# A change to a kernel

A Trainium2 kernel in raw Bass. Each change is traced through the code before it is run; then its result is given, and at the end why.

## The inputs

From the reference program:

~~~python
kernel_name = 'mk_recurrent_d2_jaxref_r8_1112e0'
~~~

The reference program's inputs, by name, type and shape:

~~~text
L0_attn_x: float32 [16, 256, 128]
L0_attn_W_qkv: float32 [384, 128]
L0_attn_W_out: float32 [128, 128]
L0_attn_b_out: float32 [128]
L0_ffn_gate_w: float32 [128, 8]
L0_ffn_w1: float32 [8, 128, 64]
L0_ffn_b1: float32 [8, 64]
L0_ffn_w2: float32 [8, 64, 128]
L0_ffn_b2: float32 [8, 128]
L1_attn_theta_K: float32 [128, 128]
L1_attn_theta_V: float32 [128, 128]
L1_attn_theta_Q: float32 [128, 128]
L1_attn_W0: float32 [128, 128]
L1_attn_b0: float32 [128]
L1_ffn_Wg: float32 [128, 8]
L1_ffn_W1: float32 [8, 128, 512]
L1_ffn_b1: float32 [8, 512]
L1_ffn_W2: float32 [8, 512, 128]
L1_ffn_b2: float32 [8, 128]
~~~

## The kernel

This version passes the check below. Parts that the changes do not touch are left out, as marked.

~~~python
from contextlib import ExitStack
import concourse.bass as bass
from concourse import mybir
F32 = mybir.dt.float32
BF16 = mybir.dt.bfloat16
I32 = mybir.dt.int32
U32 = mybir.dt.uint32
ALU = mybir.AluOpType
ACT = mybir.ActivationFunctionType
AX = mybir.AxisListType
P = 128
LN_EPS = 1e-5
# ... lines 13 to 26 left out
HALVES = 2
UNIT = HALVES * P
RING = 4
ROW = P + 2
COL_ID, COL_W = P, P + 1
CHOICES = 2
def two_block_kernel(nc, x, W_qkv, W_out, b_out, gate_w, w1_0, b1_0, w2_0, b2_0,
                     theta_K, theta_V, theta_Q, W0, b0, Wg, W1, b1, W2, b2, out):
    seqs, seq_len, D = x.shape
    E = gate_w.shape[1]
    HID0 = E * w1_0.shape[2]
    F = W1.shape[2]
    assert D == P and seq_len == 2 * P
    n_tiles = seqs * seq_len // P
    groups = n_tiles // TILES
    J0 = HID0 // P
# ... lines 43 to 56 stand in the diff
            return ctx.enter_context(nc.sbuf_tensor(name, shape, dt))
        def bank(name):
            return ctx.enter_context(nc.psum_tensor(name, [P, 512], F32))
        def sem(name):
            return ctx.enter_context(nc.semaphore(name))
        x_all = sb("x_all", [P, n_tiles, D])
        w1_all = sb("w1_all", [P, E, F])
        w2_all = sb("w2_all", [P, HT, D])
# ... lines 65 to 69 left out
        nat = sb("nat", [P, 8, P])
# ... lines 71 to 74 left out
        b2_all = sb("b2_all", [P, E, D])
# ... lines 76 to 85 left out
        b1T = sb("b1T", [P, HT + J0])
# ... lines 87 to 94 left out
        expert_of = sb("expert_of", [E, J0, P], BF16)
        before = sb("before", [P, P], BF16)
# ... lines 97 to 103 stand in the diff
        v4 = [sb(f"v4{b}", [P, TILES]) for b in range(2)]
        seed = [sb(f"seed{b}", [P, TILES], I32) for b in range(2)]
# ... lines 106 to 134 left out
        slot = [sb(f"slot_{i}", [P, CHOICES, TILES], U32) for i in range(2)]
        filled = sb("filled", [P, E])
        send = [[sb(f"send{i}_{c}", [P, TILES, ROW]) for c in range(CHOICES)] for i in range(2)]
        cnt_f = sb("cnt_f", [1, E])
# ... lines 139 to 145 stand in the diff
        nT = [sb(f"nT_{i}", [P, TILES, P]) for i in range(2)]
        qkT = [sb(f"qkT_{i}", [P, TILES, P]) for i in range(2)]
# ... lines 148 to 154 left out
        s1 = sb("s1", [P, n_tiles, D])
        ring = sb("ring", [P, RING, HALVES, ROW])
# ... lines 157 to 165 stand in the diff
        res_c = [w1_all[:, :, :].rearrange("p e (a d) -> p (e a) d", d=D), w2_all[:, :, :]]
        psA = [bank(f"psA{i}") for i in range(2)]
# ... lines 168 to 176 stand in the diff
        w_small = sem("w_small")
        w_l0 = sem("w_l0")
        w_l1 = sem("w_l1")
        consts = sem("consts")
        pool_order = sem("pool_order")
        prep_ps = sem("prep_ps")
        prep_sb = sem("prep_sb")
        prep_dve = sem("prep_dve")
        count_order = sem("count_order")
# ... lines 186 to 203 stand in the diff
            "kT_ps", "kT_ready", "qT_ps", "qT_ready", "n_ps", "n_ready", "qk_ps", "qk_ready",
            "cross_ps", "cross_ready", "res_ps", "res_ready",
            "qk_raw", "cross_raw", "res_raw", "s1_raw",
# ... lines 207 to 212 left out
            "u1_ps", "u1_ready", "res2_ps", "res2_ready", "u2_ps", "u2_ready", "o_ps",
            "s1_ready",
# ... lines 215 to 230 stand in the diff
        assert J0 == 4 and JOINS_C == 3 and LEVELS == 7
        PERIOD = (
            "C kT", "C landed", "C qT", "D half4", "A ln0", "B hid0 0", "C gram_q", "D join4",
            "A xt0", "C sel1", "C resid", "B hid0 1", "D half5", "C gram_n", "A lg0", "D join5",
            "B hid0 2", "A k", "C gram_x", "A sel0", "D turn", "B hid0 3", "C half1", "D half6",
# ... lines 236 to 242 stand in the diff
                    if stage in stages:
                        work(step, p - LAG[stage] if LAG[stage] else p, (par + LAG[stage]) % 2)
            period(0, 0, "A")
            period(1, 1, "AB")
            period(2, 0, "ABC")
            with eng.Fori(3, groups - 1, 2) as p:
                period(p, 1)
# ... lines 250 to 262 stand in the diff
            half = groups // 2
            sp.dma_start(x_all[:, 0:TILES, :], x_rows[:, 0:TILES, :]).then_inc(x_in[0], 16)
            for n, w in ((NAT_Q, W_qkv[0:D, :]), (NAT_K, W_qkv[D:2 * D, :]),
                         (NAT_V, W_qkv[2 * D:3 * D, :]), (NAT_OUT, W_out),
                         (NAT_TK, theta_K), (NAT_TV, theta_V), (NAT_TQ, theta_Q), (NAT_W0, W0)):
                sp.dma_start(nat[:, n, :], w).then_inc(w_small, 16)
            sp.dma_start(w1_l0[:, :, :], w1_0.rearrange("e d h -> d e h")).then_inc(w_l0, 16)
            sp.dma_start(w2_l0[:, :, :], w2_0.rearrange("e h d -> (e h) d")
                         .rearrange("(j p) d -> p j d", p=P)).then_inc(w_l0, 16)
            sp.dma_start(x_all[:, TILES:, :], x_rows[:, TILES:, :]).then_inc(x_in[1], 16)
# ... lines 273 to 302 stand in the diff
                    sp.dma_start(res_c[c][:, g * TILES:(g + 1) * TILES, :],
                                 results[at:at + GW, :].rearrange("(t p) d -> p t d", p=P)
                                 ).then_inc(res_in[g], 16)
            for g in range(groups):
                sp.wait_ge(S["x2_ready"], g + 1)
                sp.dma_start(out_rows[:, g * TILES:(g + 1) * TILES, :],
                             x_all[:, g * TILES:(g + 1) * TILES, :]).then_inc(S["x_out"], 16)
            sp.wait_ge(S["x_out"], 16 * groups)
        @block.gpsimd
        def _(pool):
            done = [0]
            def ordered(ins):
                ins.then_inc(pool_order, 1)
# ... lines 316 to 318 left out
            pool.affine_select(out=ident[:, :], in_=ident[:, :], compare_op=ALU.not_equal, fill=1.0,
                               base=0, pattern=[[-1, P]], channel_multiplier=1).then_inc(consts, 1)
            pool.memset(ones_row[:, :], 1.0)
            pool.memset(v0[:, :, D:D + 1], 1.0)
            for e in range(E):
                pool.memset(rank_w[:, :, e:e + 1], float(E - e))
            pool.memset(mask_x[:, 0::2, :], -RATE)
            pool.memset(mask_x[:, 1::2, :], 1.0)
            for e in range(E):
# ... lines 328 to 334 stand in the diff
            pool.memset(mask_q[:, :], 1.0)
            pool.memset(mask_lv[:, :, :], 0.0)
            ordered(pool.memset(expert_of[:, :, :], 0.0))
            pool.affine_select(out=mask_n[:, :], in_=mask_n[:, :], compare_op=ALU.is_gt, fill=0.0,
                               base=0, pattern=[[1, P]], channel_multiplier=-1)
            pool.affine_select(out=mask_q[:, :], in_=mask_q[:, :], compare_op=ALU.is_ge, fill=0.0,
# ... lines 341 to 349 stand in the diff
            for lv in range(LEVELS):
                b = 1 << lv
                odd = mask_lv[:, lv, :].rearrange("p (n a b) -> p n a b", a=2, b=b)[:, :, 1, :]
                ordered(pool.memset(odd, 1.0))
                ordered(pool.affine_select(out=odd, in_=odd, compare_op=ALU.is_ge, fill=0.0, base=0,
                                           pattern=[[-2 * b, P // (2 * b)], [0, b]],
                                           channel_multiplier=1))
                last = pool.affine_select(out=odd, in_=odd, compare_op=ALU.is_ge, fill=0.0,
                                          base=b - 1, pattern=[[2 * b, P // (2 * b)], [0, b]],
# ... lines 359 to 365 stand in the diff
                        wait_on(pool, n, g + 1)
                    pool.sem_inc(apart, 1)
                def four(m):
                    return m.unsqueeze(1).broadcast_to([P, TILES, P])
# ... lines 370 to 373 left out
                elif step == "landed" and not (isinstance(g, int) and g == 0):
                    pool.wait_ge(S["rows_sent"], g * GROUP_SENDS)
                    pool.sem_inc(S["rows_landed"], 1)
                elif step == "gram_q":
                    ready("qk_raw")
                    pool.tensor_tensor(qkT[par][:, :, :], raw[0][:, :, :], four(mask_q[:, :]),
                                       ALU.mult).then_inc(S["qk_ready"], 1)
                elif step == "gram_x":
                    ready("cross_raw")
                    pool.tensor_tensor(crossT[par][:, :, :], raw[1][:, :, :], mask_x[:, :, :],
                                       ALU.mult).then_inc(S["cross_ready"], 1)
                elif step == "resid":
                    ready("res_raw")
                    pool.tensor_tensor(res[par][:, :, :], res[par][:, :, :], four(cb0[:, :]),
                                       ALU.subtract).then_inc(S["res_ready"], 1)
                elif step == "rank":
                    ready("xn1_ready")
                    for c in range(CHOICES):
                        last = pool.tensor_copy(send[par][c][:, :, COL_ID:COL_ID + 1].bitcast(I32),
# ... lines 393 to 398 stand in the diff
                            pool.indirect_dma_start(
                                routed[:, :], bass.IndirectOffsetOnAxis(ap=slot[par][:, c, t:t + 1], axis=0),
                                send[par][c][:, t, :], None).then_inc(S["rows_sent"], 16)
                elif step == "att":
                    ready("s0_raw")
                    pool.tensor_tensor(s0[par][:, :, :], s0[par][:, :, :], four(bias_rows[:, 0, :]),
                                       ALU.add).then_inc(S["s0_ready"], 1)
                elif step == "out":
# ... lines 407 to 425 stand in the diff
                    pool.wait_ge(S["x2_ready"], g - 1)
                pool.wait_ge(S["s1_ready"], groups)
                pool.tensor_tensor(mix2[g % 2][:, :, :], s1[:, g * TILES:(g + 1) * TILES, :],
                                   res_c[0][:, g * TILES:(g + 1) * TILES, :],
                                   ALU.mult).then_inc(S["mix_ready"], 1)
# ... lines 431 to 442 left out
        def _(pe):
            mm = nc.tensor.matmul
            tr = nc.tensor.transpose
            pe.wait_ge(consts, 2)
# ... lines 447 to 454 left out
            mm(psB[0][:, 0:2 * D], ones_row[:, :], rows[:, :], start=True, stop=True).then_inc(prep_ps, 1)
# ... lines 456 to 459 left out
            mm(psB[1][:, 0:P], nat[:, NAT_V, :], woutT[:, :], start=True, stop=True)
            mm(psB[1][:, P:2 * P], nat[:, NAT_TK, :], w0T[:, :], start=True, stop=True)
# ... lines 462 to 467 stand in the diff
                def ready(name, per=1, k=1):
                    wait_on(pe, name, g * per + k)
                h, xT0, xT = g, xnT0[par], xnT1[par]
                if step == "xt0":
                    ready("xn0_ready")
                    wait_on(pe, "s0_raw", g)
# ... lines 474 to 493 left out
                elif step == "q":
                    ready("k0_ready")
                    mm(psA[0][:, :], wqT[:, :], xT0[:, :], start=True, stop=True).then_inc(S["q0_ps"], 1)
# ... lines 497 to 597 left out
                elif step.startswith("join"):
# ... lines 599 to 602 left out
                    if lv == JOINS_C + 1:
                        wait_on(pe, "s1_raw", g)
# ... lines 605 to 634 left out
                elif step == "out":
                    ready("u2_ready")
                    ready("qk_ready")
                    for t in range(TILES):
                        o = psD[1][:, col(t)]
                        mm(o, xT[:, col(t)], m_out[:, :], start=True, stop=False)
                        if t % 2:
# ... lines 642 to 672 stand in the diff
            f = nc.scalar.activation
# ... lines 674 to 680 left out
            f(b1T[:, :], psA[1][:, 3 * P:3 * P + HT + J0], ACT.Copy).then_inc(prep_sb, 1)
# ... lines 682 to 687 left out
            for n in range(2):
# ... lines 689 to 694 stand in the diff
                def ready(name, per=1, k=1):
                    wait_on(act, name, g * per + k)
                if step == "xt0":
                    ready("xt0_ps")
                    f(xnT0[par][:, :], psA[0][:, :], ACT.Copy).then_inc(S["xt0_ready"], 1)
                elif step == "v":
                    ready("v0_ps")
                    f(v0[:, :, 0:D], tiles(psA[1]), ACT.Copy).then_inc(S["v0_ready"], 1)
                elif step == "kv":
                    ready("kv0_ps")
                    f(kv0[:, :, :], psA[1][:, :].rearrange("p (s d) -> p s d", s=2)[:, :, 0:D + 1],
                      ACT.Copy).then_inc(S["kv0_ready"], 1)
# ... lines 707 to 711 left out
                elif step == "selT":
                    ready("selT_ps")
                    f(selT[par][:, :], psA[0][0:E, :], ACT.Copy)
                    f(selT_b[par][:, :], psA[0][0:E, :], ACT.Copy).then_inc(S["selTb_ready"], 1)
                elif step == "att":
# ... lines 717 to 720 left out
                    last.then_inc(S["s0_raw"], 1)
                elif step.startswith("hid0"):
                    j = int(step[4:])
                    ready("hid0_ps", J0, j + 1)
                    f(h0T[:, j, :], psB[0][:, :], ACT.Gelu,
                      bias=b1T[:, HT + j:HT + j + 1]).then_inc(S["gelu0_ready"], 1)
# ... lines 727 to 735 left out
                elif step == "xt1":
                    ready("xt1_ps")
                    f(xnT1[par][:, :], psB[1][:, :], ACT.Copy).then_inc(S["xt1_ready"], 1)
                elif step == "kT":
                    ready("kT_ps")
                    f(kT[:, :], psC[0][:, :], ACT.Copy).then_inc(S["kT_ready"], 1)
                elif step == "qT":
                    ready("qT_ps")
                    f(qT[:, :], psC[1][:, :], ACT.Copy).then_inc(S["qT_ready"], 1)
                elif step == "gram_q":
                    ready("one_ready")
                    ready("qk_ps")
                    f(raw[0][:, :, :], tiles(psC[1]), ACT.Copy, bias=1.0).then_inc(S["qk_raw"], 1)
                elif step == "gram_x":
                    ready("cross_ps")
                    f(raw[1][:, :, :], tiles(psC[0]), ACT.Copy, bias=1.0).then_inc(S["cross_raw"], 1)
                elif step == "resid":
                    ready("res_ps")
                    f(res[par][:, :, :], tiles(psC[1]), ACT.Copy).then_inc(S["res_raw"], 1)
                elif step.startswith("half"):
# ... lines 756 to 758 left out
                    f(pn[c][:, :, :], tiles((psC, psD)[c][0]), ACT.Copy).then_inc(S[f"p{lv}_ready"], 1)
# ... lines 760 to 768 left out
                elif step == "out":
                    ready("o_ps")
# ... lines 771 to 790 stand in the diff
                    act.wait_ge(S["x2_ready"], g - 1)
                f(th1[g % 2][:, :, :], res_c[0][:, g * TILES:(g + 1) * TILES, :], ACT.Tanh,
                  scale=0.5).then_inc(S["silu1_ready"], 1)
        @block.vector
# ... lines 795 to 800 stand in the diff
                    dve.wait_ge(S[s], value)
                dve.sem_inc(apart, 1)
            dve.wait_ge(prep_dve, 1)
            v.tensor_tensor(m_res[:, :], tvT[:, :], psB[1][:, P:2 * P], ALU.subtract).then_inc(prep_dve, 1)
            dve.wait_ge(prep_dve, 2)
            v.tensor_scalar(m_res[:, :], m_res[:, :], RATE, None, ALU.mult).then_inc(prep_sb, 1)
# ... lines 807 to 814 stand in the diff
                return ap.unsqueeze(2).broadcast_to([P, TILES, E])
            def layer_norm(b, h, link, to):
# ... lines 817 to 833 left out
                if b == 1:
                    wait_on(dve, "rows_landed", h - 1)
# ... lines 836 to 839 left out
            def shifted(b, ps, link, h):
                G = gates[b]
# ... lines 842 to 844 left out
                v.tensor_tensor(d, lg, bc(G["m4"][:, :]), ALU.subtract).then_inc(S[f"lg{b}_read"], 1)
                wait_on(dve, f"lg{b}_read", h + 1)
                v.tensor_scalar(d, d, EXP_FLOOR, None, ALU.max).then_inc(S[f"d{b}_ready"], 1)
            def two_largest(b, link, h):
                G = gates[b]
                d, tie, first, d2 = (G[n][:, :, :] for n in ("d_lg", "tie", "first", "d2"))
# ... lines 851 to 861 left out
            def softmax(b, link, h):
                G = gates[b]
# ... lines 864 to 871 left out
            def work(step, g, par):
# ... lines 873 to 891 left out
                elif step == "tok0":
                    softmax(0, in_a, g)
                    G = gates[0]
# ... lines 895 to 918 left out
                elif step == "mix0":
# ... lines 920 to 927 left out
                    v.scalar_tensor_tensor(xg, mix[:, :, :], 0.5, xg, ALU.mult,
                                           ALU.add).then_inc(S["x1_ready"], 1)
# ... lines 930 to 939 left out
                elif step == "pw1":
                    softmax(1, in_c, g)
                    G = gates[1]
# ... lines 943 to 950 left out
                    v.tensor_tensor(pw[:, :, :], ex, bc(m4), ALU.mult).then_inc(S["pw_ready"], 1)
                    ready("pw_ready")
                    v.tensor_tensor(pick[:, 0], G["first"][:, :, :], pw[:, :, :], ALU.mult)
# ... lines 954 to 956 left out
                elif step == "rank":
                    G = gates[1]
# ... lines 959 to 964 left out
                    v.tensor_tensor(pick[:, 2], G["first"][:, :, :], place[:, :, :], ALU.mult)
                    in_c(v.tensor_tensor(pick[:, 3], G["tie"][:, :, :], place[:, :, :], ALU.mult))
                    for c in range(CHOICES):
                        last = v.tensor_reduce(slot_f[:, c, :], pick[:, 2 + c], AX.X, ALU.add)
# ... lines 969 to 974 stand in the diff
                                           ALU.add, ALU.mult).then_inc(S["n_ready"], 1)
                    wait_apart(g + 1, "one_ready", "n_ready")
                    v.copy_predicated(xinvT[par][:, :, :], four(mask_lv[:, 0, :].bitcast(I32)),
# ... lines 978 to 990 left out
                elif step == "cross":
                    ready("res2_ps")
                    v.tensor_tensor(res2[:, :, :], tiles(psD[1])[:, 0:2, :], res[par][:, 1::2, :],
# ... lines 994 to 1045 stand in the diff
                dve.wait_ge(S["mix_ready"], g + 1)
                dve.wait_ge(S["silu1_ready"], g + 1)
                v.scalar_tensor_tensor(m, th1[g % 2][:, :, :], 1.0, m, ALU.add,
                                       ALU.mult).then_inc(count_order, 1)
                dve.wait_ge(count_order, counted[0] + g + 1)
                v.scalar_tensor_tensor(x_all[:, ts, :], m, 0.5, x_all[:, ts, :], ALU.mult,
                                       ALU.add).then_inc(S["x2_ready"], 1)
            for g in range(groups):
                ts = slice(g * TILES, (g + 1) * TILES)
                dve.wait_ge(res_in[g], 16 * CHOICES)
                v.tensor_tensor(res_c[0][:, ts, :], res_c[0][:, ts, :], res_c[1][:, ts, :],
                                ALU.add).then_inc(S["sum_ready"], 1)
# ... lines 1058 to 1083 left out
~~~

## The check

Each version is built for the chip and then run in the instruction-level simulator with its race detector on. The run must end, and the outputs must be finite and agree with the reference within bounds. A version can fail by a data race, a semaphore race, a deadlock, NaN or inf, wrong values, a read of memory that it has not written, or a refusal by the build. The simulator fills memory that was never written with NaN and refuses most reads of bytes that still belong to an earlier tile.

## Change 1, to the kernel above

~~~diff
--- before.py
+++ after.py
@@ -43,14 +43,15 @@
     JF = F // P
     HT = E * JF
     tokens = n_tiles * P
-    REGION = tokens + UNIT
+    REGION = tokens + 2 * UNIT
+    FILLINGS = 3
     GROUP_SENDS = 16 * CHOICES * TILES
     GW = TILES * P
     RATE = 2.0 * LR / D
     x_rows = x.rearrange("s (h p) d -> p (s h) d", p=P)
     out_rows = out.rearrange("s (h p) d -> p (s h) d", p=P)
     routed = nc.dram_tensor("routed", (E * REGION, ROW), F32, kind="Internal").ap()
-    results = nc.dram_tensor("results", (CHOICES * tokens + UNIT, D), F32, kind="Internal").ap()
+    results = nc.dram_tensor("results", (CHOICES * tokens + 2 * FILLINGS * UNIT, D), F32, kind="Internal").ap()
     ctx = ExitStack()
     with ctx:
         def sb(name, shape, dt=F32):
@@ -97,7 +98,7 @@
         ones_b = sb("ones_b", [P, P], BF16)
         region0 = sb("region0", [P, E])
         ids = sb("ids", [P, CHOICES, n_tiles], I32)
-        fill = sb("fill", [P, HALVES, ROW])
+        fill = sb("fill", [P, 2, HALVES, ROW])
         rank_w = sb("rank_w", [P, TILES, E])
         stats = [sb(f"stats{b}", [P, TILES, 6]) for b in range(2)]
         mv = [sb(f"mv{b}", [P, TILES, 2]) for b in range(2)]
@@ -139,7 +140,7 @@
         cnt_i = sb("cnt_i", [1, E], I32)
         units_i = sb("units_i", [1, E], I32)
         bound_f = sb("bound_f", [1, E + 1])
-        table = sb("table", [1, 2 * E + 1], I32)
+        table = sb("table", [1, 2 * E + 2], I32)
         kT = sb("kT", [P, GW])
         qT = sb("qT", [P, GW])
         raw = [sb(f"raw{i}", [P, TILES, P]) for i in range(2)]
@@ -157,9 +158,9 @@
         xu = sb("xu", [P, HALVES, D])
         xuT = sb("xuT", [P, UNIT])
         h1T = h0T[:, 0:JF, 0:UNIT]
-        yb = sb("yb", [P, HALVES, D])
-        yw = sb("yw", [P, HALVES, D])
-        y_to = sb("y_to", [P, HALVES], U32)
+        yw = nat[:, 0:2 * HALVES, :].rearrange("p (i a) d -> p i a d", i=2)
+        yb = nat[:, 2 * HALVES:3 * HALVES, :]
+        y_to = sb("y_to", [P, 2, HALVES], U32)
         y_wt = sb("y_wt", [P, HALVES])
         th1 = [hg0T[:, i, :].rearrange("p (t d) -> p t d", t=TILES) for i in range(2)]
         mix2 = [hg0T[:, 2 + i, :].rearrange("p (t d) -> p t d", t=TILES) for i in range(2)]
@@ -168,9 +169,9 @@
         psB = [bank(f"psB{i}") for i in range(2)]
         psC = [bank(f"psC{i}") for i in range(2)]
         psD = [bank(f"psD{i}") for i in range(2)]
-        psH = [*psA, *psB]
-        psX = psC[0]
-        psY = psC[1]
+        psH = psA
+        psX = psB[0]
+        psY = [psB[1], psC[0]]
         def tiles(ps):
             return ps[:, :].rearrange("p (t d) -> p t d", t=TILES)
         x_in = [sem(f"x_in{i}") for i in range(2)]
@@ -186,18 +187,21 @@
         apart = sem("apart")
         table_ready = sem("table_ready")
         fill_in = sem("fill_in")
+        prefilled = sem("prefilled")
+        ring_given = sem("ring_given")
+        all_landed = sem("all_landed")
         res_in = [sem(f"res_in{g}") for g in range(groups)]
         order = {st: sem(f"order_{st}") for st in "ABC"}
         S = {n: sem(n) for n in (
             "stats0_ready", "stats1_ready", "xn0_ready", "xt0_ps", "xt0_ready", "k0_ps", "k0_ready", "v0_ps", "v0_ready", "q0_ps",
             "q0_ready", "lg0_ps", "lg0_read", "d0_ready", "tanh0_ready", "sel0_ready", "sel_ready", "kv0_ps",
-            "kv0_ready", "att_ps", "z0_ready", "s0_raw", "s0_ready", "selT_ps", "selT_ready", "selTb_ready",
+            "kv0_ready", "att_ps", "z0_ready", "s0_raw", "s0_ready", "selT_ps", "selTb_ready",
             "hid0_ps",
             "gelu0_ready",
             "selb_ps",
             "hg0_ready",
             "y0_ps", "gg0_ready", "silu0_ready", "x1_ready", "xn1_ready", "xt1_ps", "xt1_ready",
-            "lg1_ps", "lg1_read", "sel1_ready", "d1_ready", "tanh1_ready", "pw_ready", "rank_ps", "rank_read",
+            "lg1_ps", "lg1_read", "sel1_ready", "d1_ready", "tanh1_ready", "pw_ready", "rank_ps",
             "slots_ready", "copy_sent",
             "rows_sent",
             "rows_landed",
@@ -215,16 +219,19 @@
             "unit_in",
             "ring_free",
             "xu_ready", "xuT_ps", "xuT_ready",
-            "hid_ps", "gelu_ready",
-            "y_ps",
+            "hid_ps",
+            "gelu_ready",
+            "h1_free",
             "yb_ready",
             "yw_ready",
-            "y_sent",
+            "y_sent0", "y_sent1",
             "y_landed",
             "sum_ready", "mix_ready", "silu1_ready", "x2_ready", "x_out",
         )}
         SEEDED = {"s0_raw": 1, "s1_raw": 1, "lg1_read": 1, f"xinvT{JOINS_C}_ready": 1,
-                  "rows_landed": 2}
+                  "rows_landed": 2,
+                  "yb_ready": 1, "y_landed": 2, "unit_in": 1, "ring_free": RING, "h1_free": JF,
+                  "gelu_ready": JF, "yw_ready": 1}
         def wait_on(eng, name, value):
             eng.wait_ge(S[name], value + SEEDED.get(name, 0))
         LAG = {"A": 0, "B": 1, "C": 2, "D": 3}
@@ -236,7 +243,17 @@
             "C pw1", "A q", "C join1", "D join6", "A tok0", "B y0", "C rank", "B mix0", "C half2",
             "D u1", "A v", "D cross", "C join2", "A kv", "D u2", "A selT", "D out", "B ln1",
             "C half3", "A att", "C join3", "B xt1", "B lg1")
-        def first_pass(eng, work):
+        CLOSE = (
+            "C kT", "C landed", "C sel1", "C qT", "D half4", "C gram_n", "C pw1", "D join4", "C gram_q",
+            "C rank", "D half5", "C resid", "C gram_x", "D join5", "C half1", "D turn", "C join1",
+            "D half6", "C half2", "D join6", "C join2", "D u1", "C half3", "D cross", "C join3",
+            "D u2", "D out", "E half4",
+            "U first", "U hid 0", "E join4", "U gelu 0", "U hid 1", "E half5", "U out 0", "E join5",
+            "U hid 2", "E turn", "U out 1", "E half6", "U hid 3", "E join6", "U out 2", "E u1",
+            "U hid 4", "E cross", "U out 3", "E u2", "U hid 5", "E out", "U out 4", "U hid 6",
+            "U out 5", "U hid 7", "U out 6")
+        assert E == 8
+        def first_pass(eng, work, unit_work):
             def period(p, par, stages="ABCD"):
                 for entry in PERIOD:
                     stage, step = entry.split(" ", 1)
@@ -250,13 +267,28 @@
                 period(p + 1, 0)
             period(groups - 1, 1)
             period(groups, 0, "BCD")
-            period(groups + 1, 1, "CD")
-            period(groups + 2, 0, "D")
-        MAX_UNITS = (CHOICES * tokens) // UNIT + E
+            for entry in CLOSE:
+                stage, step = entry.split(" ", 1)
+                if stage == "U":
+                    what, *k = step.split()
+                    unit_work(what, *map(int, k))
+                else:
+                    g = groups - 2 if stage == "D" else groups - 1
+                    work(step, g, g % 2)
+        MAX_UNITS = (CHOICES * tokens) // UNIT + 2 * E
         def unit_bounds(eng):
             eng.wait_ge(table_ready, 1)
-            return [eng.value_load(table[0:1, e:e + 1], min_val=0, max_val=MAX_UNITS)
+            return [eng.value_load(table[0:1, e:e + 1], min_val=E, max_val=MAX_UNITS)
                     for e in range(E + 1)]
+        def other_units(eng, hid, out):
+            bounds = unit_bounds(eng)
+            for e in range(E):
+                hid(bounds[e], e)
+                out(bounds[e] - 1, e - 1 if e else E - 1, e)
+                with eng.Fori(bounds[e] + 1, bounds[e + 1]) as u:
+                    hid(u, e)
+                    out(u - 1, e, e)
+            out(bounds[E] - 1, E - 1, None)
         block = ctx.enter_context(nc.Block())
         @block.sync
         def _(sp):
@@ -273,30 +305,41 @@
             sp.dma_start(w1_all[:, :, :], W1.rearrange("e d f -> d e f")).then_inc(w_l1, 16)
             sp.dma_start(w2_all[:, :, :], W2.rearrange("e f d -> (e f) d")
                          .rearrange("(k p) d -> p k d", p=P)).then_inc(w_l1, 16)
-            sp.sem_inc(S["unit_in"], 1)
+            sp.wait_ge(consts, 2)
+            for e in range(E):
+                sp.dma_start(routed[e * REGION:e * REGION + 2 * UNIT, :]
+                             .rearrange("(n p) d -> p n d", p=P),
+                             ring[:, 2 * (e % 2):2 * (e % 2) + 2, :, :]
+                             .rearrange("p r a d -> p (r a) d")).then_inc(prefilled, 16)
+            sp.wait_ge(prefilled, 16 * E)
+            sp.sem_inc(ring_given, 1)
+            sp.sem_inc(S["unit_in"], SEEDED["unit_in"])
             bounds = unit_bounds(sp)
+            free = [sp.value_load(table[0:1, E + 1 + e:E + 2 + e], min_val=e * REGION,
+                                  max_val=e * REGION + tokens) for e in range(E)]
             wait_on(sp, "rows_landed", groups)
             for e in range(E):
-                free = sp.value_load(table[0:1, E + 1 + e:E + 2 + e], min_val=e * REGION,
-                                     max_val=e * REGION + tokens)
-                sp.dma_start(routed[bass.ds(free, UNIT), :].rearrange("(a p) d -> p a d", p=P),
-                             fill[:, :, :]).then_inc(fill_in, 16)
+                sp.dma_start(routed[bass.ds(free[e], UNIT), :].rearrange("(a p) d -> p a d", p=P),
+                             fill[:, e % 2, :, :]).then_inc(fill_in, 16)
             sp.wait_ge(fill_in, 16 * E)
             def load_unit(u, row):
-                sp.wait_ge(S["unit_in"], u * 16 + 1)
+                wait_on(sp, "unit_in", u * 16)
                 sp.sem_inc(apart, 1)
-                sp.wait_ge(S["ring_free"], u + 1)
+                wait_on(sp, "ring_free", u - RING + 1)
                 sp.dma_start(ring[:, bass.ds(u % RING, 1), :, :].rearrange("p r a d -> p (r a) d"),
                              routed[bass.ds(row, UNIT), :].rearrange("(a p) d -> p a d", p=P)
                              ).then_inc(S["unit_in"], 16)
             for e in range(E):
+                load_unit(e, e * REGION)
+            for e in range(E):
                 with sp.Fori(bounds[e], bounds[e + 1]) as u:
-                    load_unit(u, nc.s_assert_within((u - bounds[e]) * UNIT + e * REGION,
-                                                    e * REGION, e * REGION + tokens))
+                    load_unit(u, nc.s_assert_within((u - bounds[e] + 1) * UNIT + e * REGION,
+                                                    e * REGION, e * REGION + tokens + UNIT))
             load_unit(bounds[E], 0)
-            sp.wait_ge(S["unit_in"], bounds[E] * 16 + 17)
-            sp.wait_ge(S["y_landed"], bounds[E] + 1)
+            load_unit(bounds[E] + 1, 0)
+            wait_on(sp, "unit_in", (bounds[E] + 2) * 16)
             sp.sem_inc(apart, 1)
+            sp.wait_ge(all_landed, 1)
             for g in range(groups):
                 for c in range(CHOICES):
                     at = c * tokens + g * GW
@@ -328,7 +371,8 @@
                 pool.memset(region0[:, e:e + 1], float(e * REGION))
             pool.memset(ones_b[:, :], 1.0)
             pool.memset(before[:, :], 1.0)
-            pool.memset(fill[:, :, :], 0.0)
+            pool.memset(fill[:, :, :, :], 0.0)
+            pool.memset(ring[:, :, :, :], 0.0)
             for c in range(CHOICES):
                 pool.iota(ids[:, c, :], pattern=[[P, n_tiles]], base=c * tokens, channel_multiplier=1)
             pool.memset(mask_n[:, :], -RATE)
@@ -341,9 +385,14 @@
                                base=0, pattern=[[1, P]], channel_multiplier=-1)
             pool.affine_select(out=before[:, :], in_=before[:, :], compare_op=ALU.is_gt, fill=0.0,
                                base=0, pattern=[[1, P]], channel_multiplier=-1)
-            for a in range(HALVES):
-                pool.iota(fill[:, a, COL_ID:COL_ID + 1].bitcast(I32), pattern=[[0, 1]],
-                          base=CHOICES * tokens + a * P, channel_multiplier=1)
+            ringed = ring[:, :, :, :]
+            for parity in range(2):
+                for n in range(FILLINGS):
+                    for a in range(HALVES):
+                        at = (fill[:, parity, a, COL_ID:COL_ID + 1] if n == 0 else
+                              ringed[:, 2 * parity + n - 1, a, COL_ID:COL_ID + 1])
+                        pool.iota(at.bitcast(I32), pattern=[[0, 1]], channel_multiplier=1,
+                                  base=CHOICES * tokens + ((parity * FILLINGS + n) * HALVES + a) * P)
             eo = expert_of[:, :, :].rearrange("e j (a h) -> e (j a) h", h=HID0 // E)
             pool.affine_select(out=eo, in_=eo, compare_op=ALU.not_equal, fill=1.0,
                                base=0, pattern=[[-1, E], [0, HID0 // E]], channel_multiplier=1)
@@ -359,7 +408,7 @@
                                           channel_multiplier=-1)
             last.then_inc(consts, 1)
             pool.sem_inc(S["rows_landed"], SEEDED["rows_landed"])
-            pool.sem_inc(S["y_landed"], 1)
+            pool.sem_inc(S["y_landed"], SEEDED["y_landed"])
             def work(step, g, par):
                 def ready(*names):
                     for n in names:
@@ -393,6 +442,8 @@
                                                 ids[:, c, group].unsqueeze(2))
                     pool.tensor_copy(send[par][1][:, :, 0:D],
                                      send[par][0][:, :, 0:D]).then_inc(S["copy_sent"], 1)
+                    if isinstance(g, int) and g == 0:
+                        pool.wait_ge(ring_given, 1)
                     ready("copy_sent", "slots_ready")
                     for t in range(TILES):
                         for c in range(CHOICES):
@@ -407,19 +458,32 @@
                     ready("s1_raw")
                     pool.tensor_tensor(s1[:, group, :], s1[:, group, :],
                                        four(bias_rows[:, 1, :]), ALU.add).then_inc(S["s1_ready"], 1)
-            first_pass(pool, work)
-            pool.wait_ge(S["rows_sent"], groups * GROUP_SENDS)
-            pool.sem_inc(S["rows_landed"], 1)
-            bounds = unit_bounds(pool)
-            with pool.Fori(0, bounds[E]) as u:
-                pool.wait_ge(S["yw_ready"], u + 1)
+            def send_results(u, par):
+                wait_on(pool, "yw_ready", u + 1)
                 pool.sem_inc(apart, 1)
                 for a in range(HALVES):
                     pool.indirect_dma_start(
-                        results[:, :], bass.IndirectOffsetOnAxis(ap=y_to[:, a:a + 1], axis=0),
-                        yw[:, a, :], None).then_inc(S["y_sent"], 16)
-                pool.wait_ge(S["y_sent"], (u + 1) * (16 * HALVES))
-                pool.sem_inc(S["y_landed"], 1)
+                        results[:, :], bass.IndirectOffsetOnAxis(ap=y_to[:, par, a:a + 1], axis=0),
+                        yw[:, par, a, :], None).then_inc(S[f"y_sent{par}"], 16)
+                if not (isinstance(u, int) and u == 0):
+                    pool.wait_ge(S[f"y_sent{1 - par}"], (u + par) * (8 * HALVES))
+                    pool.sem_inc(S["y_landed"], 1)
+            def unit_work(what, k=0):
+                if what == "first":
+                    pool.wait_ge(S["rows_sent"], groups * GROUP_SENDS)
+                    pool.sem_inc(S["rows_landed"], 1)
+                elif what == "out":
+                    send_results(k, k % 2)
+            first_pass(pool, work, unit_work)
+            send_results(E - 1, 1)
+            pool.wait_ge(table_ready, 1)
+            pairs_end = pool.value_load(table[0:1, 2 * E + 1:2 * E + 2], min_val=E,
+                                        max_val=MAX_UNITS + 1)
+            with pool.Fori(E, pairs_end, 2) as u:
+                send_results(u, 0)
+                send_results(u + 1, 1)
+            pool.wait_ge(S["y_sent1"], pairs_end * (8 * HALVES))
+            pool.sem_inc(all_landed, 1)
             for g in range(groups):
                 pool.wait_ge(S["sum_ready"], g + 1)
                 if g >= 2:
@@ -462,6 +526,7 @@
             mm(psB[1][:, 2 * P:3 * P], nat[:, NAT_TQ, :], w0T[:, :], start=True, stop=True).then_inc(prep_ps, 1)
             pe.wait_ge(prep_sb, 5)
             pe.wait_ge(w_l0, 32)
+            pe.sem_inc(S["h1_free"], SEEDED["h1_free"])
             def col(t):
                 return slice(t * P, (t + 1) * P)
             def work(step, g, par):
@@ -642,31 +707,39 @@
                             mm(o, crossT[par][:, t, :], upd[:, t - 1, :], start=False, stop=False)
                         last = mm(o, qkT[par][:, t, :], upd[:, t, :], start=False, stop=True)
                     last.then_inc(S["o_ps"], 1)
-            first_pass(pe, work)
-            pe.wait_ge(w_l1, 32)
-            bounds = unit_bounds(pe)
-            wait_on(pe, "s1_raw", groups)
             def turn(u):
                 pe.wait_ge(S["xu_ready"], u + 1)
                 for a in range(HALVES):
                     last = tr(psX[:, a * P:(a + 1) * P], xu[:, a, :], ident[:, :])
                 last.then_inc(S["xuT_ps"], 1)
-            turn(0)
-            for e in range(E):
-                with pe.Fori(bounds[e], bounds[e + 1]) as u:
-                    pe.wait_ge(S["xuT_ready"], u + 1)
-                    for j in range(JF):
-                        mm(psH[j][:, 0:UNIT], w1_all[:, e, j * P:(j + 1) * P], xuT[:, :],
-                           start=True, stop=True).then_inc(S["hid_ps"], 1)
-                    turn(u + 1)
-                    pe.wait_ge(S["yb_ready"], u + 1)
+            def hid(u, e):
+                pe.wait_ge(S["xuT_ready"], u + 1)
+                for j in range(JF):
+                    if j % 2 == 0:
+                        wait_on(pe, "gelu_ready", (u - 1) * JF + j + 2)
+                    last = mm(psH[j // 2][:, (j % 2) * UNIT:(j % 2 + 1) * UNIT],
+                              w1_all[:, e, j * P:(j + 1) * P], xuT[:, :], start=True, stop=True)
+                    if j % 2:
+                        last.then_inc(S["hid_ps"], 1)
+                turn(u + 1)
+            def out(u, f, e):
+                wait_on(pe, "yb_ready", u)
+                for k in range(JF):
+                    wait_on(pe, "gelu_ready", u * JF + k + 1)
                     for a in range(HALVES):
-                        for k in range(JF):
-                            if a == 0:
-                                pe.wait_ge(S["gelu_ready"], u * JF + k + 1)
-                            last = mm(psY[:, a * P:(a + 1) * P], h1T[:, k, a * P:(a + 1) * P],
-                                      w2_all[:, e * JF + k, :], start=(k == 0), stop=(k == JF - 1))
-                    last.then_inc(S["y_ps"], 1)
+                        last = mm(psY[a][:, 0:D], h1T[:, k, a * P:(a + 1) * P],
+                                  w2_all[:, f * JF + k, :], start=(k == 0), stop=(k == JF - 1))
+                    last.then_inc(S["h1_free"], 1)
+            def unit_work(what, k=0):
+                if what == "first":
+                    pe.wait_ge(w_l1, 32)
+                    turn(0)
+                elif what == "hid":
+                    hid(k, k)
+                elif what == "out":
+                    out(k, k, None)
+            first_pass(pe, work, unit_work)
+            other_units(pe, hid, out)
         @block.scalar
         def _(act):
             load_small(act)
@@ -689,6 +762,7 @@
                 f(b2_all[:, n * E // 2:(n + 1) * E // 2, :], tiles(psC[n]), ACT.Copy)
             f(wvo[:, :], psB[1][:, 0:P], ACT.Copy)
             f(m_out[:, :], psB[1][:, 2 * P:3 * P], ACT.Copy).then_inc(prep_dve, 1)
+            act.sem_inc(S["gelu_ready"], SEEDED["gelu_ready"])
             act.sem_inc(S["s0_raw"], SEEDED["s0_raw"])
             act.sem_inc(S["s1_raw"], SEEDED["s1_raw"])
             def work(step, g, par):
@@ -771,20 +845,31 @@
                     act.sem_inc(apart, 1)
                     f(s1[:, bass.ds(g * TILES, TILES), :], tiles(psD[1]),
                       ACT.Copy).then_inc(S["s1_raw"], 1)
-            first_pass(act, work)
-            bounds = unit_bounds(act)
             def turned(u):
                 act.wait_ge(S["xuT_ps"], u + 1)
                 f(xuT[:, :], psX[:, 0:UNIT], ACT.Copy).then_inc(S["xuT_ready"], 1)
-            turned(0)
-            for e in range(E):
-                with act.Fori(bounds[e], bounds[e + 1]) as u:
-                    for j in range(JF):
-                        n = e * JF + j
-                        act.wait_ge(S["hid_ps"], u * JF + j + 1)
-                        f(h1T[:, j, :], psH[j][:, 0:UNIT], ACT.Gelu,
-                          bias=b1T[:, n:n + 1]).then_inc(S["gelu_ready"], 1)
-                    turned(u + 1)
+            def gelus(u, e):
+                for j in range(JF):
+                    n = e * JF + j
+                    if j % 2 == 0:
+                        act.wait_ge(S["hid_ps"], u * (JF // 2) + j // 2 + 1)
+                    wait_on(act, "h1_free", (u - 1) * JF + j + 1)
+                    f(h1T[:, j, :], psH[j // 2][:, (j % 2) * UNIT:(j % 2 + 1) * UNIT], ACT.Gelu,
+                      bias=b1T[:, n:n + 1]).then_inc(S["gelu_ready"], 1)
+            def out(u, f, e):
+                if e is not None:
+                    gelus(u + 1, e)
+            def unit_work(what, k=0):
+                if what == "first":
+                    turned(0)
+                elif what == "hid":
+                    turned(k + 1)
+                elif what == "gelu":
+                    gelus(0, 0)
+                elif what == "out":
+                    gelus(k + 1, k + 1)
+            first_pass(act, work, unit_work)
+            other_units(act, lambda u, e: turned(u + 1), out)
             for g in range(groups):
                 act.wait_ge(S["sum_ready"], g + 1)
                 if g >= 2:
@@ -795,6 +880,11 @@
         def _(dve):
             v = nc.vector
             links = dict.fromkeys("ABC", 0)
+            counted = [0]
+            def then(ins):
+                ins.then_inc(count_order, 1)
+                counted[0] += 1
+                dve.wait_ge(count_order, counted[0])
             CHAIN = {"A": CHAIN_A, "B": CHAIN_B, "C": CHAIN_C}
             def wait_apart(value, *signals):
                 for s in signals:
@@ -807,8 +897,9 @@
             dve.wait_ge(consts, 2)
             dve.sem_inc(S["lg1_read"], SEEDED["lg1_read"])
             dve.sem_inc(S[f"xinvT{JOINS_C}_ready"], SEEDED[f"xinvT{JOINS_C}_ready"])
-            dve.sem_inc(S["yb_ready"], 1)
-            dve.sem_inc(S["ring_free"], RING)
+            dve.sem_inc(S["yb_ready"], SEEDED["yb_ready"])
+            dve.sem_inc(S["ring_free"], SEEDED["ring_free"])
+            dve.sem_inc(S["yw_ready"], SEEDED["yw_ready"])
             v.tensor_copy(filled[:, :], region0[:, :]).then_inc(prep_dve, 1)
             dve.wait_ge(prep_dve, 3)
             def bc(ap):
@@ -969,6 +1060,8 @@
                     in_c(last)
                     v.tensor_copy(slot[par][:, :, :], slot_f[:, :, :]).then_inc(S["slots_ready"], 1)
                     assert links["C"] == CHAIN_C, links
+                    if isinstance(g, int) and g == groups - 1:
+                        make_table()
                 elif step == "gram_n":
                     ready("n_ps")
                     v.scalar_tensor_tensor(nT[par][:, :, :], tiles(psC[0]), 1.0, four(mask_n[:, :]),
@@ -994,52 +1087,62 @@
                                     ALU.add).then_inc(S["res2_ready"], 1)
             dve.wait_ge(x_in[0], 16)
             dve.wait_ge(x_in[1], 16)
-            first_pass(dve, work)
-            counted = [0]
-            def then(ins):
-                ins.then_inc(count_order, 1)
-                counted[0] += 1
-                dve.wait_ge(count_order, counted[0])
-            then(v.tensor_tensor(cnt_f[:, :], filled[0:1, :], region0[0:1, :], ALU.subtract))
-            then(v.tensor_scalar(cnt_i[:, :], cnt_f[:, :], float(UNIT - 1), None, ALU.add))
-            then(v.tensor_scalar(units_i[:, :], cnt_i[:, :], UNIT.bit_length() - 1, None,
-                                 ALU.logical_shift_right))
-            then(v.tensor_scalar(cnt_f[:, :], units_i[:, :], 1.0, None, ALU.max))
-            then(v.memset(bound_f[:, 0:1], 0.0))
-            for e in range(E):
-                then(v.tensor_tensor(bound_f[:, e + 1:e + 2], bound_f[:, e:e + 1],
-                                     cnt_f[:, e:e + 1], ALU.add))
-            v.tensor_copy(table[:, E + 1:2 * E + 1], filled[0:1, :])
-            v.tensor_copy(table[:, 0:E + 1], bound_f[:, :]).then_inc(table_ready, 1)
-            bounds = unit_bounds(dve)
+            def make_table():
+                then(v.tensor_tensor(cnt_f[:, :], filled[0:1, :], region0[0:1, :], ALU.subtract))
+                then(v.tensor_scalar(cnt_i[:, :], cnt_f[:, :], float(UNIT - 1), None, ALU.add))
+                then(v.tensor_scalar(units_i[:, :], cnt_i[:, :], UNIT.bit_length() - 1, None,
+                                     ALU.logical_shift_right))
+                then(v.tensor_scalar(cnt_f[:, :], units_i[:, :], 2.0, -1.0, ALU.max, ALU.add))
+                then(v.memset(bound_f[:, 0:1], float(E)))
+                for e in range(E):
+                    then(v.tensor_tensor(bound_f[:, e + 1:e + 2], bound_f[:, e:e + 1],
+                                         cnt_f[:, e:e + 1], ALU.add))
+                then(v.tensor_scalar(units_i[:, 0:1], bound_f[:, E:E + 1], 1.0, None, ALU.add))
+                v.tensor_scalar(table[:, 2 * E + 1:2 * E + 2], units_i[:, 0:1], 1, 1,
+                                ALU.logical_shift_right, ALU.logical_shift_left)
+                v.tensor_copy(table[:, E + 1:2 * E + 1], filled[0:1, :])
+                v.tensor_copy(table[:, 0:E + 1], bound_f[:, :]).then_inc(table_ready, 1)
             def take(u):
-                dve.wait_ge(S["unit_in"], u * 16 + 17)
+                wait_on(dve, "unit_in", u * 16 + 16)
                 v.tensor_scalar(xu[:, :, :],
                                 ring[:, bass.ds(u % RING, 1), :, 0:D].rearrange("p r a d -> p (r a) d"),
                                 1.0, None, ALU.mult).then_inc(S["xu_ready"], 1)
-            take(0)
-            for e in range(E):
-                with dve.Fori(bounds[e], bounds[e + 1]) as u:
-                    dve.wait_ge(S["xuT_ps"], u + 1)
-                    take(u + 1)
-                    dve.wait_ge(S["y_ps"], u + 1)
-                    v.tensor_tensor(yb[:, :, :], psY[:, 0:UNIT].rearrange("p (a d) -> p a d", a=HALVES),
-                                    b2_all[:, e, :].unsqueeze(1).broadcast_to([P, HALVES, D]),
-                                    ALU.add).then_inc(S["yb_ready"], 1)
-                    dve.wait_ge(S["y_landed"], u + 1)
-                    at = ring[:, bass.ds(u % RING, 1), :, :]
-                    v.tensor_scalar(y_to[:, :].unsqueeze(2),
-                                    at[:, :, :, COL_ID:COL_ID + 1].bitcast(I32)
-                                    .rearrange("p r a d -> p (r a) d"), 0.0, None, ALU.add)
-                    v.tensor_scalar(y_wt[:, :].unsqueeze(2), at[:, :, :, COL_W:COL_W + 1]
-                                    .rearrange("p r a d -> p (r a) d"), 1.0, None,
-                                    ALU.mult).then_inc(S["ring_free"], 1)
-                    dve.wait_ge(S["ring_free"], u + 1 + RING)
-                    dve.wait_ge(S["yb_ready"], u + 2)
-                    for a in range(HALVES):
-                        last = v.tensor_scalar(yw[:, a, :], yb[:, a, :], y_wt[:, a:a + 1], None,
-                                               ALU.mult)
-                    last.then_inc(S["yw_ready"], 1)
+            def take_ahead(u):
+                dve.wait_ge(S["xuT_ps"], u + 2)
+                take(u + 2)
+            def results_of(u, f):
+                wait_on(dve, "h1_free", (u + 1) * JF)
+                wait_on(dve, "yw_ready", u)
+                for a in range(HALVES):
+                    last = v.tensor_tensor(yb[:, a, :], psY[a][:, 0:D], b2_all[:, f, :], ALU.add)
+                last.then_inc(S["yb_ready"], 1)
+                wait_on(dve, "y_landed", u - 1)
+                at = ring[:, bass.ds(u % RING, 1), :, :]
+                mine = bass.ds(u % 2, 1)
+                v.tensor_scalar(y_to[:, mine, :].rearrange("p r a -> p (r a)").unsqueeze(2),
+                                at[:, :, :, COL_ID:COL_ID + 1].bitcast(I32)
+                                .rearrange("p r a d -> p (r a) d"), 0.0, None, ALU.add)
+                v.tensor_scalar(y_wt[:, :].unsqueeze(2), at[:, :, :, COL_W:COL_W + 1]
+                                .rearrange("p r a d -> p (r a) d"), 1.0, None,
+                                ALU.mult).then_inc(S["ring_free"], 1)
+                wait_on(dve, "ring_free", u + 1)
+                wait_on(dve, "yb_ready", u + 1)
+                for a in range(HALVES):
+                    last = v.tensor_scalar(yw[:, mine, a, :], yb[:, a:a + 1, :], y_wt[:, a:a + 1],
+                                           None, ALU.mult)
+                last.then_inc(S["yw_ready"], 1)
+            def unit_work(what, k=0):
+                if what == "first":
+                    take(0)
+                    dve.wait_ge(S["xuT_ps"], 1)
+                    take(1)
+                elif what == "hid":
+                    take_ahead(k)
+                elif what == "out":
+                    results_of(k, k)
+            first_pass(dve, work, unit_work)
+            other_units(dve, lambda u, e: take_ahead(u), lambda u, f, e: results_of(u, f))
+            dve.sem_inc(S["yw_ready"], 1)
             def finish(g):
                 ts = slice(g * TILES, (g + 1) * TILES)
                 m = mix2[g % 2][:, :, :]
~~~

### Trace

1. Inventory, in diff order.
 - REGION grows to tokens+512, results gains 2·3·256 rows, `fill` gets a parity axis, and `table` is 2E+2 long.
 - `yw` and `yb` become views of `nat`, and `y_to` gets a parity axis.
 - psH becomes psA (two hidden slices of one unit per bank), psX is psB[0], psY is psB[1] and psC[0].
 - New semaphores are prefilled, ring_given, all_landed, h1_free, y_sent0/1. `selT_ready`, `rank_read`, `y_ps` and `y_sent` go. SEEDED grows.
 - CLOSE replaces the last two periods and interleaves units 0..7. `other_units` runs the rest.
 - SP prefills routed from `ring`, loads the first eight units, then the others.
 - Pool fills `ring` and uses two-deep result sends. PE, ACT and DVE get pipelined units, and `make_table` moves into the last "C rank".

2. Prefill. Pool memsets `ring`, passes `ordered(pool.memset(expert_of...))`, then writes ids with iota, and a later `last.then_inc(consts, 1)` follows more ordered instructions. SP waits `consts` 2, sends eight DMAs and waits `prefilled` 16·8=128, the full total. Pool waits `ring_given` at C group 0, which is the integer 0 in `period(2, 0, "ABC")`. Prefill, scatter and the later fill are thus ordered. `ring` is next written by `load_unit`, after the prefill wait.

3. Do the dummy rows collide in `results`? Ids run from CHOICES·tokens to +((1·3+2)·2+1)·128+127 = +1535, inside 1536. At most units u and u-1 are in flight. Two units of one expert use distinct rows: `fill` once, then the n=1 and n=2 prefill. Neighbouring experts have opposite parity, and 7 to 0 does too. An expert with 100 rows has rows 100..355 from fill and 356..511 prefilled, so both units read written bytes.

4. Table. Per expert max(units,2)-1 beyond the first, `bound_f[0]`=8, total T=bounds[8]. T ≤ tokens·2/256+16, the stated maximum. pairs_end is T+1 shifted right and left by 1, so T rounded up to even. It sits at column 2E+1 of a 2E+2 row. `then` orders the chain, `counted` is defined before use, and `finish` adds `counted[0]`. All table columns are written by or before the instruction carrying `table_ready`.

5. Input pipe. Waits: load u needs unit_in 16u+1 and ring_free u+1. For u=4, ring_free 5 means results of unit 0 are read; DVE's "U out 0" precedes "U hid 2", which takes unit 4. For unit 9, "U hid 7" needs results 5, and "U out 5" precedes it. In `other_units`, hid(8) takes unit 10 and needs results 0..6; "U out 6" is before it. At the end take reaches T+1, and SP loads T and T+1. No cycle appears here.

6. xu and xuT. take(k+2) waits xuT_ps k+2, so turn(k+1) has read xu. turn(k+1) follows PE's wait xuT_ready k+1, so ACT has read psX. ACT writes xuT for k+1 after xuT_ps k+2, behind hid(k)'s matmuls; the Trainium skill states that matmuls complete in program order. These reuses are ordered.

7. Hidden values. PE unit 0, j=0 waits gelu_ready (-4)+2+4=2, and the seed 4 meets it. Unit 1, j=0 waits 6: both halves of psA[0] read. Each half is a single start-and-stop matmul, so the second start clears only status bits. ACT waits hid_ps 2u+j//2+1, after the odd j, so PE and ACT do not share a bank. ACT unit 1, j=0 waits h1_free 5, after PE has read h1T slice 0. PE out(0), k waits gelu_ready k+5. All close.

8. Output. PE out(u) waits yb_ready u+1. DVE waits h1_free 4(u+1)+4, after the last matmul on both psY banks, then yw_ready u+1 before overwriting yb. y_landed: DVE unit u waits u+1; after send(u-1) it is 2+(u-1), meaning u-2 has landed, which frees the parity slot.

9. Pool sums. u=1 waits y_sent0 32, u=2 waits y_sent1 32, u=8 waits y_sent1 128 = four odd units of 32. The final wait is y_sent1 at 16·pairs_end, which is every odd unit; the last even unit was awaited inside the preceding send. With T odd the extra send repeats unit T-2's rows and values, already landed.

10. Can the trailing `dve.sem_inc(S["yw_ready"], 1)` stand in for the last real yw? Before unit T-1 finishes the count is 1+(T-1)=T. Pool waits T+1 for that unit. The sem_inc follows `last.then_inc(S["yw_ready"], 1)` with no wait between. The Trainium skill's PSUM page says a sequencer-only increment may fire before earlier engine work completes. On such an account pool could pass early. Whether `sem_inc` is modelled so here is not shown. Every other printed pairing puts the seed before the work or after a wait. This stays open, as a possible semaphore or data race.

11. Bank changes. take(0) follows rows_landed, which follows the last rank, so psA and psB readers of stages A and B are finished before turn(0) and hid(0). psC[0] is first used in "U out 0", after all C steps; ACT's `half3` read precedes join3. The removed `s1_raw` wait protected psD, which units do not use. yw and yb lie over `nat`, read by PE only in preparation, long before. h1T lies over h0T; stage B's y0 matmuls precede hid_ps on PE.

12. CLOSE reorders C: gram_n before gram_q, rank before resid. The PE lines for rank and resid are left out, so their banks and waits cannot be checked. The printed ACT and DVE lines give no cycle: `one_ready` is needed by both gram steps, and its producer is not shown. rank's DVE reads precede `make_table`.

13. rows_landed: 2 + (groups-1) + 1 = groups+2, which SP's wait needs. The pool's "first" supplies the last one before "U out 0", so SP can load unit 0.

14. Weighing. The counts, slots and prefill all close. The riskiest new access is the pool's read of `yw` for the last unit, guarded by the yw_ready count of step 10. If DVE's `sem_inc` is kept behind its preceding instruction, that line holds; otherwise a semaphore race is the first failure. The unseen C reordering is second. The forecast leans to a pass, with a semaphore race as the chief alternative.

Verdict before the run: it passes the check (chance of passing: 64 in 100).

### Result

The version failed with a semaphore race.

~~~text
SemaphoreRace: Pool (I-1307) waits for semaphore $241 yw_ready >= 37, which can be met by DVE (I-8474) (incremented it to 37) and also by DVE (I-8475) (incremented it to 38): on hardware the wait may pass after either.
~~~

## Trying a fix

Step 10 found it. I-8475 is the trailing `dve.sem_inc(S["yw_ready"], 1)`, making 38; I-8474 is unit 35's last `yw` write, making 37, which Pool awaits. Only issue order separates them, so the vector engine must await 37 before adding the extra one.

~~~diff
--- before.py
+++ after.py
@@ -290,4 +290,5 @@
                     out(u - 1, e, e)
             out(bounds[E] - 1, E - 1, None)
+            return bounds[E]
         block = ctx.enter_context(nc.Block())
         @block.sync
@@ -1142,5 +1143,6 @@
                     results_of(k, k)
             first_pass(dve, work, unit_work)
-            other_units(dve, lambda u, e: take_ahead(u), lambda u, f, e: results_of(u, f))
+            units_end = other_units(dve, lambda u, e: take_ahead(u), lambda u, f, e: results_of(u, f))
+            wait_on(dve, "yw_ready", units_end)
             dve.sem_inc(S["yw_ready"], 1)
             def finish(g):
~~~

The wait asks for `bounds[E]` + 1, here 37: one seed and 36 units. The extra increment is then ordered after every increment that Pool's wait counts. The awaited instruction needs nothing from the new wait, so no cycle arises, and `bounds[E]` is already held for the last `out`. Earlier units already wait through `yw_ready` in `results_of`. The remaining risk is a fault in the closing sums that this race hid; a pass is likely. Chance of passing: 88 in 100.

The patched version passed the check.

The pass confirms that the wait for `bounds[E]` + 1 orders the extra increment after all the products; the patched version was not run on a chip. It cures the fault and gives up nothing: the vector engine's next printed step, `dve.wait_ge(res_in[g], 16 * CHOICES)`, already depends on `all_landed`, after the last product. The unit total here is 36, which is even, so the pass does not try the extra send of an odd total.

## Why change 1 failed

The deciding rule is the one for a wait for at least a count: an increment that it does not count, but that could meet it in place of one that it counts, must be ordered after the wait or after the increments that it counts. Before the change every `yw_ready` increment came from a product, and each next product waited for `y_landed`, which Pool raised after its own wait.

A chip is exposed too: Pool could send stale `yw` rows to `results` (not run).

The trace in hindsight. Step 10 found the place and the right mechanism, then let it go: "Whether `sem_inc` is modelled so here is not shown." The page that it cites lists semaphore ops among sequencer-only instructions and says that an increment on a trailing nop is not a completion signal, so the step had the rule it needed. Its arithmetic (count T before the last product, Pool waiting for T+1) already proved that either increment meets the wait.

Step 14 left the matter conditional on `sem_inc` being "kept behind its preceding instruction", which no printed line provides, and still leaned to a pass. The same code shows the safe form: Pool's `pool.sem_inc(all_landed, 1)` follows a wait on `y_sent1`.

The recounted waits of steps 8 and 9 hold. Step 9 described the extra send of an odd total, which is what needs the spare count, but no step noted that for an even total nothing waits for that count. Step 1's "results gains 2·3·256 rows" is a slip without effect: the spare rows go from 256 to 1536, a gain of 1280, and step 3 uses the right 1536. Step 11's remark that the removed `s1_raw` wait protected psD is also wrong without effect: the units that followed that wait wrote only psA, psB and psC.

To carry over. When a change adds an increment to a semaphore, look at each wait for at least a count that does not count it. If it could meet the wait in place of an increment that the wait counts, it must be ordered after that wait, or after the increments that the wait counts. Issue order alone gives neither to a bare `sem_inc` behind an engine instruction; a wait for that instruction's count between them, as here, gives the second.
